# A change to a kernel

A Trainium2 kernel in raw Bass. Each change is traced through the code before it is run; then its result is given, and at the end why.

## The inputs

From the reference program:

~~~python
kernel_name = 'mk_rec_standalone_d1_rec_r8_06926e'
_drawn_inputs = setup_inputs
def setup_inputs(seed: int=0):
    np.random.seed(seed)
    _w = jnp.asarray
    def _rec_inputs():
        import jax
        import jax.numpy as jnp
        _rk = jax.random.key(seed)
        r_inputs = -0.000292821 + 1.00034 * jax.random.normal(jax.random.fold_in(_rk, 1), (1024, 32, 64), jnp.float32)
        return r_inputs
    r_inputs = _rec_inputs()
    def _L0_rec_setup():
        import jax, jax.numpy as jnp
        import numpy as np
        B, F_SIZE, DIM = (256, 32, 64)
        LAYER_SIZES = (128, 128)
        def _cin_forward(inputs, Ws, bs):
            batch, _, dim = inputs.shape
            x0 = inputs
            h = inputs
            finals = []
            n_layers = len(Ws)
            for i in range(n_layers):
                H = h.shape[1]
                M = x0.shape[1]
                z = jnp.einsum('bhd,bmd->bhmd', h, x0).reshape(batch, H * M, dim)
                out = jnp.einsum('bcd,oc->bod', z, Ws[i]) + bs[i][None, :, None]
                out = jax.nn.relu(out)
                size = Ws[i].shape[0]
                if i != n_layers - 1:
                    h = out[:, :size // 2, :]
                    finals.append(out[:, size // 2:, :])
                else:
                    finals.append(out)
            result = jnp.concatenate(finals, axis=1)
            return jnp.sum(result, axis=-1)
        key = jax.random.key(seed)
        k1, k2, k3 = jax.random.split(key, 3)
        inputs = jax.random.normal(k1, (B, F_SIZE, DIM), dtype=jnp.float32)
        W0 = jax.random.normal(k2, (128, F_SIZE * F_SIZE), dtype=jnp.float32) * 0.03
        b0 = jnp.zeros((128,), dtype=jnp.float32)
        W1 = jax.random.normal(k3, (128, 64 * F_SIZE), dtype=jnp.float32) * 0.03
        b1 = jnp.zeros((128,), dtype=jnp.float32)
        return {'inputs': inputs, 'W0': W0, 'b0': b0, 'W1': W1, 'b1': b1}
    _L0_rec_all = _L0_rec_setup()
    _L0_rec_in = {k: v for k, v in _L0_rec_all.items() if k in ('W0', 'b0', 'W1', 'b1')}
    del _L0_rec_all
    return {'r_inputs': r_inputs, 'L0_rec_W0': _L0_rec_in['W0'], 'L0_rec_b0': _L0_rec_in['b0'], 'L0_rec_W1': _L0_rec_in['W1'], 'L0_rec_b1': _L0_rec_in['b1']}
def setup_inputs(seed=0):
    import zlib
    import numpy as np
    out = dict(_drawn_inputs(seed))
    spreads = {'L0_rec_b0': (0.0, 0.1), 'L0_rec_b1': (0.0, 0.1)}
    factors = {}
    for name, (base, spread) in spreads.items():
        noise = np.random.default_rng([zlib.crc32(name.encode()), seed]).standard_normal(out[name].shape)
        drawn = base * np.exp(spread * noise) if base else spread * noise
        out[name] = jnp.asarray(drawn.astype(out[name].dtype))
    for name, factor in factors.items():
        out[name] = (out[name] * factor).astype(out[name].dtype)
    return out
~~~

## The kernel

This version passes the check below.

~~~python
from contextlib import ExitStack
import concourse.bass as bass
from concourse import mybir
F32 = mybir.dt.float32
F32R = mybir.dt.float32r
ALU = mybir.AluOpType
ACT = mybir.ActivationFunctionType
AX_X = mybir.AxisListType.X
P = 128
N = 512
H = 64
DIM = 64
BPC = N // DIM
BODY = 4
LEAD = 3
RING = 4
GPC = 5
SLABS = (4, 4, 4, 4, 3)
BY_POOL = (3, 3, 3, 3, 1)
BY_DVE = (0, 0, 0, 0, 1)
SPLIT = tuple(p + d for p, d in zip(BY_POOL, BY_DVE))
assert SPLIT[0:4] == (3, 3, 3, 3)
PAIRS = 40
COPY1, COPY2, COPY3 = [(0, 0, 40)], [(40, 0, 24), (104, 24, 16)], [(64, 0, 40)]
def past(count, n):
    return not isinstance(count, int) or count >= n
def build(nc, fields, spread, w0, w0swap, w1, takes, b0, b1, outT):
    S = fields.shape[1]
    CHUNKS = S // N
    BATCH = S // DIM
    assert CHUNKS % BODY == 0 and (BODY * GPC) % RING == 0
    with ExitStack() as ctx:
        def sb(name, shape, dt=F32):
            return ctx.enter_context(nc.sbuf_tensor(name, shape, dt))
        def ps(name, shape):
            return ctx.enter_context(nc.psum_tensor(name, shape, F32))
        def sem(name):
            return ctx.enter_context(nc.semaphore(name))
        qv = sb("qv", [P, BODY, 5, N])
        au = sb("au", [P, 2, 2, N])
        z = sb("z", [P, RING, 4, N])
        zh = sb("zh", [P, RING, 4, N], F32R)
        zl = sb("zl", [P, RING, 4, N], F32R)
        pair_h = sb("pair_h", [P, 2, N], F32R)
        pair_l = sb("pair_l", [P, N], F32R)
        staged_w1 = z[:, RING - 2].rearrange("p s n -> p (s n)").rearrange("p (s o) -> p s o", o=P)
        staged = z[:, RING - 1].rearrange("p s n -> p (s n)").rearrange("p (s o) -> p s o", o=P)
        staged_w0, staged_w0swap = staged[:, 0:5], staged[:, 5:10]
        w0f = sb("w0f", [P, 5, P])
        w0h = sb("w0h", [P, 5, P], F32R)
        w0l = sb("w0l", [P, 5, P], F32R)
        wuv_low = sb("wuv_low", [P, P])
        wuv = sb("wuv", [P, P], F32R)
        w1f = sb("w1f", [P, 4, P])
        w1h = sb("w1h", [P, 16, P], F32R)
        w1l = sb("w1l", [P, 16, P], F32R)
        takes_sb = sb("takes_sb", [P, 2])
        b0_sb = sb("b0_sb", [P, 1])
        b1_sb = sb("b1_sb", [P, 1])
        h = sb("h", [H, 2, N])
        p_sb = sb("p_sb", [P, 2, 4, N])
        r1 = sb("r1", [P, N])
        sum0 = sb("sum0", [P, BATCH + BODY * BPC])
        sum1 = sb("sum1", [P, BATCH])
        p_ps = ps("p_ps", [P, 4, N])
        au_ps = ps("au_ps", [P, 2, N])
        out0 = ps("out0", [P, N])
        out1 = ps("out1", [P, N])
        w0_loaded = sem("w0_loaded")
        w1_loaded = sem("w1_loaded")
        qv_loaded = [sem(f"qv_loaded{s}") for s in range(BODY)]
        au_loaded = [sem(f"au_loaded{s}") for s in range(BODY)]
        w0f_ready = sem("w0f_ready")
        w0h_ready = sem("w0h_ready")
        w0l_ready = sem("w0l_ready")
        w1h_ready = sem("w1h_ready")
        w1l_ready = sem("w1l_ready")
        au_ready = sem("au_ready")
        z_ready = sem("z_ready")
        zh_ready = sem("zh_ready")
        zl_pool_ready = sem("zl_pool_ready")
        zl_dve_ready = sem("zl_dve_ready")
        pair_ready = sem("pair_ready")
        pair_h_ready = sem("pair_h_ready")
        pair_l_ready = sem("pair_l_ready")
        group_done = sem("group_done")
        layer0_done = sem("layer0_done")
        h_ready = sem("h_ready")
        p_spread = [sem(f"p_spread{s}") for s in range(2)]
        p_ready = sem("p_ready")
        r1_ready = sem("r1_ready")
        sum0_ready = sem("sum0_ready")
        sum1_ready = sem("sum1_ready")
        stored = sem("stored")
        block = ctx.enter_context(nc.Block())
        def is_last(c, n=1):
            return isinstance(c, int) and c >= CHUNKS - n
        def leads(c):
            return LEAD + (min(c, CHUNKS - LEAD) if isinstance(c, int) else c)
        def group1(c, j):
            return 4 * c + leads(c) + j
        def slot1(c, k, j):
            return (group1(c, j) if isinstance(c, int) else k * GPC + LEAD + j) % RING
        def group0(c):
            return c if isinstance(c, int) and c < LEAD else c * GPC + 4 - 4 * LEAD
        def slot0(c, k):
            return (group0(c) if isinstance(c, int) else k * GPC + 4 - 4 * LEAD) % RING
        def among1(c, j, slabs):
            has = [n > 0 for n in slabs]
            return leads(c) * has[4] + c * sum(has[:4]) + sum(has[:j + 1])
        def among0(c, slabs):
            has = [n > 0 for n in slabs]
            return (c + 1) * has[4] + (0 if isinstance(c, int) and c < LEAD else (c + 1 - LEAD) * sum(has[:4]))
        def run(eng, chunk):
            for k in range(BODY):
                chunk(k, k)
            with eng.Fori(BODY, CHUNKS - BODY, BODY) as base:
                for k in range(BODY):
                    chunk(base + k, k)
            for k in range(BODY):
                chunk(CHUNKS - BODY + k, k)
        def next_(k, n=1):
            return (k + n) % BODY
        @block.sync
        def _(sp):
            def load(c, k):
                if past(c, 2):
                    sp.wait_ge(au_ready, c - 1)
                sp.dma_start(au[:, k % 2], spread[0:2, :, bass.ds(c * N, N)].rearrange("a p n -> p a n")).then_inc(au_loaded[k], 16)
                if past(c, BODY):
                    sp.wait_ge(z_ready, (c - BODY) * GPC + LEAD + 4)
                sp.dma_start(qv[:, k, 0:4], bass.AP(fields.tensor, c * N, [[0, 16], [4 * S, 8], [S, 4], [1, N]])).then_inc(qv_loaded[k], 16)
                sp.dma_start(qv[:, k, 4], spread[2, :, bass.ds(c * N, N)]).then_inc(qv_loaded[k], 16)
            def spread_h(c, k):
                sp.wait_ge(h_ready, c + 1)
                for i in range(4):
                    sp.dma_start(p_sb[:, k % 2, i], h[i:H:4, k % 2].unsqueeze(1).to_broadcast([H // 4, 8, N])).then_inc(p_spread[k % 2], 16)
            def chunk(c, k):
                load(c, k)
                if past(c, 1):
                    spread_h(c - 1, next_(k, -1))
            sp.dma_start(staged_w0, w0).then_inc(w0_loaded, 16)
            sp.dma_start(staged_w0swap, w0swap).then_inc(w0_loaded, 16)
            run(sp, chunk)
            spread_h(CHUNKS - 1, BODY - 1)
            sp.wait_ge(sum0_ready, CHUNKS)
            sp.wait_ge(sum1_ready, CHUNKS)
            sp.dma_start(outT[0:64, :], sum0[H:P, 0:BATCH]).then_inc(stored, 16)
            sp.dma_start(outT[64:192, :], sum1[:, :]).then_inc(stored, 16)
            sp.wait_ge(stored, 32)
        @block.scalar
        def _(act):
            act.dma_start(takes_sb[:], takes).then_inc(w0_loaded, 16)
            act.dma_start(b0_sb[:], b0).then_inc(w0_loaded, 16)
            def fetch(c, k):
                act.wait_ge(au_loaded[k], 16 * (c // BODY + 1))
                if past(c, 1):
                    act.wait_ge(pair_l_ready, 2 * c)
                nc.scalar.activation(au_ps[:], au[:, k % 2], ACT.Copy).then_inc(au_ready, 1)
            def high(j, group, slot):
                if SPLIT[j]:
                    act.wait_ge(z_ready, group + 1)
                    nc.scalar.activation(zh[:, slot, 0:SPLIT[j]], z[:, slot, 0:SPLIT[j]], ACT.Copy).then_inc(zh_ready, 1)
            def high_pair(c):
                act.wait_ge(pair_ready, c + 1)
                if past(c, 1):
                    act.wait_ge(layer0_done, c)
                nc.scalar.activation(pair_h[:], au_ps[:], ACT.Copy).then_inc(pair_h_ready, 1)
            def relu_h(c, k):
                act.wait_ge(layer0_done, c + 1)
                nc.scalar.activation(h[:, k % 2], out0[0:H], ACT.Relu, bias=b0_sb[0:H]).then_inc(h_ready, 1)
            def fetch_p(c, k):
                act.wait_ge(p_spread[k % 2], 4 * 16 * (c // 2 + 1))
                if past(c, 1):
                    act.wait_ge(z_ready, group1(c - 1, 3) + 1)
                nc.scalar.activation(p_ps[:], p_sb[:, k % 2], ACT.Copy).then_inc(p_ready, 1)
            def sums0(c):
                for b in range(BPC):
                    row = out0[H:P, b * DIM:(b + 1) * DIM]
                    last = nc.scalar.activation(row, row, ACT.Relu, bias=b0_sb[H:P],
                                                accum_out=sum0[H:P, bass.ds(c * BPC + b, 1)])
                last.then_inc(sum0_ready, 1)
            def relu1(c):
                act.wait_ge(group_done, group1(c, 3) + 1)
                if past(c, 1):
                    act.wait_ge(sum1_ready, c)
                nc.scalar.activation(r1[:], out1[:], ACT.Relu, bias=b1_sb[:]).then_inc(r1_ready, 1)
            fetch(0, 0)
            act.wait_ge(w0f_ready, 1)
            nc.scalar.activation(w0h[:], w0f[:], ACT.Copy).then_inc(w0h_ready, 1)
            high(4, group0(0), slot0(0, 0))
            high_pair(0)
            act.wait_ge(w1_loaded, 3 * 16)
            nc.scalar.activation(w1h[:], staged_w1, ACT.Copy).then_inc(w1h_ready, 1)
            fetch(1, 1)
            high(4, group0(1), slot0(1, 1))
            relu_h(0, 0)
            sums0(0)
            high_pair(1)
            fetch_p(0, 0)
            fetch(2, 2)
            high(4, group0(2), slot0(2, 2))
            relu_h(1, 1)
            sums0(1)
            high_pair(2)
            def chunk(c, k):
                high(0, group1(c, 0), slot1(c, k, 0))
                if past(c, 1):
                    relu1(c - 1)
                high(1, group1(c, 1), slot1(c, k, 1))
                if not is_last(c, 2):
                    relu_h(c + 2, next_(k, 2))
                high(2, group1(c, 2), slot1(c, k, 2))
                if not is_last(c, LEAD):
                    fetch(c + LEAD, next_(k, LEAD))
                if not is_last(c, 2):
                    sums0(c + 2)
                if not is_last(c):
                    fetch_p(c + 1, next_(k))
                high(3, group1(c, 3), slot1(c, k, 3))
                if not is_last(c, LEAD):
                    high(4, group0(c + LEAD), slot0(c + LEAD, next_(k, LEAD)))
                    high_pair(c + LEAD)
            run(act, chunk)
            relu1(CHUNKS - 1)
        @block.gpsimd
        def _(pool):
            for dst, src in ((staged_w1, w1), (b1_sb[:], b1), (w1f[:], w1.rearrange("p (j i) o -> p j i o", i=4)[:, :, 3])):
                pool.dma_start(dst, src).then_inc(w1_loaded, 16)
            def low(j, highs, slot):
                if BY_POOL[j]:
                    pool.wait_ge(zh_ready, highs)
                    nc.gpsimd.tensor_tensor(zl[:, slot, 0:BY_POOL[j]], z[:, slot, 0:BY_POOL[j]],
                                            zh[:, slot, 0:BY_POOL[j]].bitcast(F32), ALU.subtract).then_inc(zl_pool_ready, 1)
            low(4, among0(0, SPLIT), slot0(0, 0))
            low(4, among0(1, SPLIT), slot0(1, 1))
            low(4, among0(2, SPLIT), slot0(2, 2))
            def chunk(c, k):
                for j in range(4):
                    low(j, among1(c, j, SPLIT), slot1(c, k, j))
                if not is_last(c, LEAD):
                    low(4, among0(c + LEAD, SPLIT), slot0(c + LEAD, next_(k, LEAD)))
            run(pool, chunk)
        @block.vector
        def _(dve):
            def products0(c, k):
                slot = slot0(c, k)
                dve.wait_ge(qv_loaded[k], 2 * 16 * (c // BODY + 1))
                dve.wait_ge(au_ready, c + 1)
                if past(c, LEAD):
                    dve.wait_ge(group_done, group0(c) - RING + 1)
                nc.vector.tensor_tensor(z[:, slot, 0:3], au_ps[:, 0].unsqueeze(1).to_broadcast([P, 3, N]), qv[:, k, 0:3], ALU.mult).then_inc(z_ready, 1)
            def products_pair(c, k):
                dve.wait_ge(z_ready, group0(c) + 1)
                nc.vector.tensor_tensor(au_ps[:], au_ps[:], qv[:, k, 3:5], ALU.mult).then_inc(pair_ready, 1)
            def products1(c, k, j):
                slot = slot1(c, k, j)
                if j == 0:
                    dve.wait_ge(p_ready, c + 1)
                if past(group1(c, j), RING):
                    dve.wait_ge(group_done, group1(c, j) - RING + 1)
                nc.vector.tensor_tensor(z[:, slot], p_ps[:], qv[:, k, j].unsqueeze(1).to_broadcast([P, 4, N]), ALU.mult).then_inc(z_ready, 1)
            def low(j, highs, slot):
                if BY_DVE[j]:
                    dve.wait_ge(zh_ready, highs)
                    some = slice(BY_POOL[j], SPLIT[j])
                    nc.vector.tensor_tensor(zl[:, slot, some], z[:, slot, some], zh[:, slot, some].bitcast(F32), ALU.subtract).then_inc(zl_dve_ready, 1)
            def low_pair(c):
                dve.wait_ge(pair_h_ready, c + 1)
                nc.vector.tensor_tensor(pair_h[64:64 + PAIRS, 1], au_ps[64:64 + PAIRS, 1], pair_h[64:64 + PAIRS, 1].bitcast(F32), ALU.subtract).then_inc(pair_l_ready, 1)
                nc.vector.tensor_tensor(pair_l[:], au_ps[:, 0], pair_h[:, 0].bitcast(F32), ALU.subtract).then_inc(pair_l_ready, 1)
            def sums1(c):
                dve.wait_ge(r1_ready, c + 1)
                nc.vector.tensor_reduce(sum1[:, bass.ds(c * BPC, BPC)], r1[:].rearrange("p (b d) -> p b d", d=DIM), AX_X, ALU.add).then_inc(sum1_ready, 1)
            dve.wait_ge(w0_loaded, 4 * 16)
            nc.vector.tensor_tensor(w0f[:], staged_w0, staged_w0swap, ALU.add).then_inc(w0f_ready, 1)
            products0(0, 0)
            products_pair(0, 0)
            dve.wait_ge(w0h_ready, 1)
            nc.vector.tensor_tensor(w0l[:], w0f[:], w0h[:].bitcast(F32), ALU.subtract).then_inc(w0l_ready, 1)
            dve.wait_ge(w0l_ready, 1)
            nc.vector.tensor_scalar(wuv_low[:], w0l[:, 4].bitcast(F32), takes_sb[:, 1:2], None, ALU.mult).then_inc(w0l_ready, 1)
            dve.wait_ge(w0l_ready, 2)
            nc.vector.scalar_tensor_tensor(wuv[:], w0h[:, 4].bitcast(F32), takes_sb[:, 0:1], wuv_low[:], ALU.mult, ALU.add).then_inc(w0l_ready, 1)
            low(4, among0(0, SPLIT), slot0(0, 0))
            low_pair(0)
            products0(1, 1)
            products_pair(1, 1)
            low(4, among0(1, SPLIT), slot0(1, 1))
            low_pair(1)
            dve.wait_ge(w1h_ready, 1)
            nc.vector.tensor_tensor(w1l[:], staged_w1, w1h[:].bitcast(F32), ALU.subtract).then_inc(w1l_ready, 1)
            dve.wait_ge(w1l_ready, 1)
            products0(2, 2)
            products_pair(2, 2)
            def chunk(c, k):
                products1(c, k, 0)
                if not is_last(c, 2):
                    low(4, among0(c + 2, SPLIT), slot0(c + 2, next_(k, 2)))
                    low_pair(c + 2)
                products1(c, k, 1)
                low(0, among1(c, 0, SPLIT), slot1(c, k, 0))
                products1(c, k, 2)
                low(1, among1(c, 1, SPLIT), slot1(c, k, 1))
                products1(c, k, 3)
                low(2, among1(c, 2, SPLIT), slot1(c, k, 2))
                if past(c, 1):
                    sums1(c - 1)
                if not is_last(c, LEAD):
                    products0(c + LEAD, next_(k, LEAD))
                    products_pair(c + LEAD, next_(k, LEAD))
                low(3, among1(c, 3, SPLIT), slot1(c, k, 3))
            run(dve, chunk)
            sums1(CHUNKS - 1)
        @block.tensor
        def _(pe):
            def contract(out, slot, j, among, opens, closes, wf, wh, wl):
                if SPLIT[j]:
                    pe.wait_ge(zh_ready, among(SPLIT))
                for n in range(SPLIT[j]):
                    nc.tensor.matmul(out, wh(n), zh[:, slot, n], start=opens and n == 0, stop=False)
                    last = nc.tensor.matmul(out, wl(n), zh[:, slot, n], start=False, stop=False)
                for n in range(SPLIT[j], SLABS[j]):
                    last = nc.tensor.matmul(out, wf(n), z[:, slot, n], start=opens and n == 0, stop=closes and n == 3 and not SPLIT[j])
                if BY_DVE[j]:
                    pe.wait_ge(zl_dve_ready, among(BY_DVE))
                if BY_POOL[j]:
                    pe.wait_ge(zl_pool_ready, among(BY_POOL))
                for n in range(SPLIT[j]):
                    last = nc.tensor.matmul(out, wh(n), zl[:, slot, n], start=False, stop=closes and n == SPLIT[j] - 1)
                last.then_inc(group_done, 1)
            def contract0(c, k):
                if past(c, 1):
                    pe.wait_ge(h_ready, c)
                    pe.wait_ge(sum0_ready, c)
                pe.wait_ge(z_ready, group0(c) + 1)
                contract(out0[:], slot0(c, k), 4, lambda slabs: among0(c, slabs), True, False,
                         lambda n: w0f[:, n], lambda n: w0h[:, n], lambda n: w0l[:, n])
                pe.wait_ge(pair_h_ready, c + 1)
                nc.tensor.matmul(out0[:], w0h[:, 3], pair_h[:, 0], start=False, stop=False)
                nc.tensor.matmul(out0[:], w0l[:, 3], pair_h[:, 0], start=False, stop=False)
                pe.wait_ge(pair_l_ready, 2 * (c + 1))
                nc.tensor.matmul(out0[:], w0h[:, 3], pair_l[:], start=False, stop=False)
                nc.tensor.matmul(out0[:], wuv[:], pair_h[:, 1], start=False, stop=True).then_inc(layer0_done, 1)
            def contract1(c, k, j):
                if j == 0 and past(c, 1):
                    pe.wait_ge(r1_ready, c)
                pe.wait_ge(z_ready, group1(c, j) + 1)
                contract(out1[:], slot1(c, k, j), j, lambda slabs: among1(c, j, slabs), j == 0, j == 3,
                         lambda n: w1f[:, j], lambda n: w1h[:, 4 * j + n], lambda n: w1l[:, 4 * j + n])
            pe.wait_ge(w0h_ready, 1)
            pe.wait_ge(w0l_ready, 3)
            contract0(0, 0)
            contract0(1, 1)
            contract0(2, 2)
            pe.wait_ge(w1_loaded, 3 * 16)
            pe.wait_ge(w1h_ready, 1)
            pe.wait_ge(w1l_ready, 1)
            def chunk(c, k):
                contract1(c, k, 0)
                contract1(c, k, 1)
                contract1(c, k, 2)
                contract1(c, k, 3)
                if not is_last(c, LEAD):
                    contract0(c + LEAD, next_(k, LEAD))
            run(pe, chunk)
def kernel(r_inputs, L0_rec_W0, L0_rec_b0, L0_rec_W1, L0_rec_b1):
    import numpy as np
    import concourse.bacc as bacc
    from concourse.bass_utils import run_bass_kernel_spmd
    x = np.asarray(r_inputs)
    B, M, D = x.shape
    fields = np.ascontiguousarray(np.transpose(x, (1, 0, 2))).reshape(M, B * D)
    pairs = np.array([(4 * k + i, 4 * k + j) for k in range(4) for i in range(4) for j in range(i, 4)])
    s, i, mb = (t.reshape(-1) for t in np.meshgrid(np.arange(4), np.arange(4), np.arange(8), indexing="ij"))
    block = np.where(s < 3, (mb + s + 1) % 8, 4 + mb % 4)
    fa = (4 * block + i)[:, None]
    fq = 4 * mb[:, None] + np.arange(4)[None, :]
    w0t = np.concatenate([np.asarray(L0_rec_W0).T, np.zeros((1, 128), np.float32)], axis=0)
    uv = np.zeros((P, 2), int)
    rows = np.full((P, 5), 1024)
    swapped = np.full((P, 5), 1024)
    rows[:, 0:4] = fa * 32 + fq
    swapped[:, 0:4] = np.where(block[:, None] != mb[:, None], fq * 32 + fa, 1024)
    takes = np.zeros((P, 2), np.float32)
    for part, copy in ((0, COPY1), (1, COPY2), (0, COPY3)):
        for first, pair, n in copy:
            u, v = pairs[pair:pair + n, 0], pairs[pair:pair + n, 1]
            uv[first:first + n] = pairs[pair:pair + n]
            rows[first:first + n, 4] = u * 32 + v
            swapped[first:first + n, 4] = np.where(u != v, v * 32 + u, 1024)
            takes[first:first + n, part] = 1
    w1 = np.asarray(L0_rec_W1).reshape(128, 16, 4, 8, 4).transpose(1, 3, 4, 2, 0).reshape(128, 16, 128)
    spread = fields[np.stack([fa[:, 0], uv[:, 0], uv[:, 1]])]
    arrays = {"fields": fields, "spread": spread, "w0": w0t[rows], "w0swap": w0t[swapped], "w1": w1, "takes": takes,
              "b0": np.asarray(L0_rec_b0).reshape(128, 1), "b1": np.asarray(L0_rec_b1).reshape(128, 1)}
    arrays = {name: np.ascontiguousarray(a) for name, a in arrays.items()}
    nc = bacc.Bacc("TRN2", target_bir_lowering=False, num_devices=1)
    args = [nc.dram_tensor(name, a.shape, mybir.dt.from_np(a.dtype), kind="ExternalInput").ap() for name, a in arrays.items()]
    outT = nc.dram_tensor("outT", (192, B), F32, kind="ExternalOutput").ap()
    build(nc, *args, outT)
    res = run_bass_kernel_spmd(nc, [arrays], core_ids=[0])
    return np.ascontiguousarray(res.results[0]["outT"].T)
~~~

## The check

Each version is built for the chip and then run in the instruction-level simulator with its race detector on. The run must end, and the outputs must be finite and agree with the reference within bounds. A version can fail by a data race, a semaphore race, a deadlock, NaN or inf, wrong values, a read of memory that it has not written, or a refusal by the build. The simulator fills memory that was never written with NaN and refuses most reads of bytes that still belong to an earlier tile.

## Change 1, to the kernel above

~~~diff
--- before.py
+++ after.py
@@ -15,11 +15,9 @@
 LEAD = 3
 RING = 4
 GPC = 5
-SLABS = (4, 4, 4, 4, 3)
-BY_POOL = (3, 3, 3, 3, 1)
-BY_DVE = (0, 0, 0, 0, 1)
-SPLIT = tuple(p + d for p, d in zip(BY_POOL, BY_DVE))
-assert SPLIT[0:4] == (3, 3, 3, 3)
+SPLIT1 = 3
+SPLIT0 = 1
+assert LEAD < BODY and BODY % RING == 0
 PAIRS = 40
 COPY1, COPY2, COPY3 = [(0, 0, 40)], [(40, 0, 24), (104, 24, 16)], [(64, 0, 40)]
 def past(count, n):
@@ -28,7 +26,7 @@
     S = fields.shape[1]
     CHUNKS = S // N
     BATCH = S // DIM
-    assert CHUNKS % BODY == 0 and (BODY * GPC) % RING == 0
+    assert CHUNKS % BODY == 0
     with ExitStack() as ctx:
         def sb(name, shape, dt=F32):
             return ctx.enter_context(nc.sbuf_tensor(name, shape, dt))
@@ -39,11 +37,14 @@
         qv = sb("qv", [P, BODY, 5, N])
         au = sb("au", [P, 2, 2, N])
         z = sb("z", [P, RING, 4, N])
-        zh = sb("zh", [P, RING, 4, N], F32R)
-        zl = sb("zl", [P, RING, 4, N], F32R)
+        zh = sb("zh", [P, RING, SPLIT1, N], F32R)
+        zl = sb("zl", [P, RING, SPLIT1, N], F32R)
         pair_h = sb("pair_h", [P, 2, N], F32R)
         pair_l = sb("pair_l", [P, N], F32R)
-        staged_w1 = z[:, RING - 2].rearrange("p s n -> p (s n)").rearrange("p (s o) -> p s o", o=P)
+        h = sb("h", [H, N])
+        p_sb = sb("p_sb", [P, 4, N])
+        r1 = sb("r1", [P, N])
+        staged_w1 = p_sb[:].rearrange("p i n -> p (i n)").rearrange("p (s o) -> p s o", o=P)
         staged = z[:, RING - 1].rearrange("p s n -> p (s n)").rearrange("p (s o) -> p s o", o=P)
         staged_w0, staged_w0swap = staged[:, 0:5], staged[:, 5:10]
         w0f = sb("w0f", [P, 5, P])
@@ -57,9 +58,6 @@
         takes_sb = sb("takes_sb", [P, 2])
         b0_sb = sb("b0_sb", [P, 1])
         b1_sb = sb("b1_sb", [P, 1])
-        h = sb("h", [H, 2, N])
-        p_sb = sb("p_sb", [P, 2, 4, N])
-        r1 = sb("r1", [P, N])
         sum0 = sb("sum0", [P, BATCH + BODY * BPC])
         sum1 = sb("sum1", [P, BATCH])
         p_ps = ps("p_ps", [P, 4, N])
@@ -78,15 +76,15 @@
         au_ready = sem("au_ready")
         z_ready = sem("z_ready")
         zh_ready = sem("zh_ready")
-        zl_pool_ready = sem("zl_pool_ready")
-        zl_dve_ready = sem("zl_dve_ready")
+        zl1_ready = sem("zl1_ready")
+        zl0_ready = sem("zl0_ready")
         pair_ready = sem("pair_ready")
         pair_h_ready = sem("pair_h_ready")
         pair_l_ready = sem("pair_l_ready")
         group_done = sem("group_done")
         layer0_done = sem("layer0_done")
         h_ready = sem("h_ready")
-        p_spread = [sem(f"p_spread{s}") for s in range(2)]
+        p_spread = sem("p_spread")
         p_ready = sem("p_ready")
         r1_ready = sem("r1_ready")
         sum0_ready = sem("sum0_ready")
@@ -105,12 +103,6 @@
             return c if isinstance(c, int) and c < LEAD else c * GPC + 4 - 4 * LEAD
         def slot0(c, k):
             return (group0(c) if isinstance(c, int) else k * GPC + 4 - 4 * LEAD) % RING
-        def among1(c, j, slabs):
-            has = [n > 0 for n in slabs]
-            return leads(c) * has[4] + c * sum(has[:4]) + sum(has[:j + 1])
-        def among0(c, slabs):
-            has = [n > 0 for n in slabs]
-            return (c + 1) * has[4] + (0 if isinstance(c, int) and c < LEAD else (c + 1 - LEAD) * sum(has[:4]))
         def run(eng, chunk):
             for k in range(BODY):
                 chunk(k, k)
@@ -123,26 +115,36 @@
             return (k + n) % BODY
         @block.sync
         def _(sp):
-            def load(c, k):
+            def load_au(c, k):
                 if past(c, 2):
                     sp.wait_ge(au_ready, c - 1)
                 sp.dma_start(au[:, k % 2], spread[0:2, :, bass.ds(c * N, N)].rearrange("a p n -> p a n")).then_inc(au_loaded[k], 16)
+            def load_qv(c, k):
                 if past(c, BODY):
                     sp.wait_ge(z_ready, (c - BODY) * GPC + LEAD + 4)
                 sp.dma_start(qv[:, k, 0:4], bass.AP(fields.tensor, c * N, [[0, 16], [4 * S, 8], [S, 4], [1, N]])).then_inc(qv_loaded[k], 16)
                 sp.dma_start(qv[:, k, 4], spread[2, :, bass.ds(c * N, N)]).then_inc(qv_loaded[k], 16)
-            def spread_h(c, k):
+            def spread_h(c):
                 sp.wait_ge(h_ready, c + 1)
                 for i in range(4):
-                    sp.dma_start(p_sb[:, k % 2, i], h[i:H:4, k % 2].unsqueeze(1).to_broadcast([H // 4, 8, N])).then_inc(p_spread[k % 2], 16)
+                    sp.dma_start(p_sb[:, i], h[i:H:4].unsqueeze(1).to_broadcast([H // 4, 8, N])).then_inc(p_spread, 16)
             def chunk(c, k):
-                load(c, k)
-                if past(c, 1):
-                    spread_h(c - 1, next_(k, -1))
+                if not is_last(c):
+                    load_au(c + 1, next_(k))
+                if not past(c, LEAD):
+                    load_qv(c, k)
+                if isinstance(c, int) and c == 2:
+                    sp.wait_ge(w1l_ready, 1)
+                if past(c, 2):
+                    spread_h(c - 2)
+                if past(c, LEAD):
+                    load_qv(c, k)
             sp.dma_start(staged_w0, w0).then_inc(w0_loaded, 16)
             sp.dma_start(staged_w0swap, w0swap).then_inc(w0_loaded, 16)
+            load_au(0, 0)
             run(sp, chunk)
-            spread_h(CHUNKS - 1, BODY - 1)
+            spread_h(CHUNKS - 2)
+            spread_h(CHUNKS - 1)
             sp.wait_ge(sum0_ready, CHUNKS)
             sp.wait_ge(sum1_ready, CHUNKS)
             sp.dma_start(outT[0:64, :], sum0[H:P, 0:BATCH]).then_inc(stored, 16)
@@ -157,24 +159,30 @@
                 if past(c, 1):
                     act.wait_ge(pair_l_ready, 2 * c)
                 nc.scalar.activation(au_ps[:], au[:, k % 2], ACT.Copy).then_inc(au_ready, 1)
-            def high(j, group, slot):
-                if SPLIT[j]:
-                    act.wait_ge(z_ready, group + 1)
-                    nc.scalar.activation(zh[:, slot, 0:SPLIT[j]], z[:, slot, 0:SPLIT[j]], ACT.Copy).then_inc(zh_ready, 1)
+            def high(group, slot, split):
+                act.wait_ge(z_ready, group + 1)
+                nc.scalar.activation(zh[:, slot, 0:split], z[:, slot, 0:split], ACT.Copy).then_inc(zh_ready, 1)
+            def high1(c, k, i):
+                high(group1(c, i), slot1(c, k, i), SPLIT1)
+            def high0(c, k):
+                high(group0(c), slot0(c, k), SPLIT0)
             def high_pair(c):
                 act.wait_ge(pair_ready, c + 1)
                 if past(c, 1):
                     act.wait_ge(layer0_done, c)
                 nc.scalar.activation(pair_h[:], au_ps[:], ACT.Copy).then_inc(pair_h_ready, 1)
-            def relu_h(c, k):
+            def relu_h(c):
                 act.wait_ge(layer0_done, c + 1)
-                nc.scalar.activation(h[:, k % 2], out0[0:H], ACT.Relu, bias=b0_sb[0:H]).then_inc(h_ready, 1)
-            def fetch_p(c, k):
-                act.wait_ge(p_spread[k % 2], 4 * 16 * (c // 2 + 1))
-                if past(c, 1):
-                    act.wait_ge(z_ready, group1(c - 1, 3) + 1)
-                nc.scalar.activation(p_ps[:], p_sb[:, k % 2], ACT.Copy).then_inc(p_ready, 1)
+                nc.scalar.activation(h[:], out0[0:H], ACT.Relu, bias=b0_sb[0:H]).then_inc(h_ready, 1)
+            def fetch_p(c, half):
+                if half == 0:
+                    act.wait_ge(p_spread, 4 * 16 * (c + 1))
+                if past(c, 1):
+                    act.wait_ge(z_ready, group1(c - 1, 2 * half + 1) + 1)
+                some = slice(2 * half, 2 * half + 2)
+                nc.scalar.activation(p_ps[:, some], p_sb[:, some], ACT.Copy).then_inc(p_ready, 1)
             def sums0(c):
+                act.wait_ge(layer0_done, c + 1)
                 for b in range(BPC):
                     row = out0[H:P, b * DIM:(b + 1) * DIM]
                     last = nc.scalar.activation(row, row, ACT.Relu, bias=b0_sb[H:P],
@@ -188,58 +196,52 @@
             fetch(0, 0)
             act.wait_ge(w0f_ready, 1)
             nc.scalar.activation(w0h[:], w0f[:], ACT.Copy).then_inc(w0h_ready, 1)
-            high(4, group0(0), slot0(0, 0))
+            high0(0, 0)
             high_pair(0)
             act.wait_ge(w1_loaded, 3 * 16)
             nc.scalar.activation(w1h[:], staged_w1, ACT.Copy).then_inc(w1h_ready, 1)
             fetch(1, 1)
-            high(4, group0(1), slot0(1, 1))
-            relu_h(0, 0)
+            high0(1, 1)
+            relu_h(0)
             sums0(0)
             high_pair(1)
+            fetch(2, 2)
+            high0(2, 2)
             fetch_p(0, 0)
-            fetch(2, 2)
-            high(4, group0(2), slot0(2, 2))
-            relu_h(1, 1)
+            fetch_p(0, 1)
+            relu_h(1)
             sums0(1)
             high_pair(2)
             def chunk(c, k):
-                high(0, group1(c, 0), slot1(c, k, 0))
-                if past(c, 1):
-                    relu1(c - 1)
-                high(1, group1(c, 1), slot1(c, k, 1))
-                if not is_last(c, 2):
-                    relu_h(c + 2, next_(k, 2))
-                high(2, group1(c, 2), slot1(c, k, 2))
+                high1(c, k, 0)
                 if not is_last(c, LEAD):
                     fetch(c + LEAD, next_(k, LEAD))
+                if past(c, 1):
+                    relu1(c - 1)
+                high1(c, k, 1)
                 if not is_last(c, 2):
                     sums0(c + 2)
+                high1(c, k, 2)
+                if not is_last(c, 2):
+                    relu_h(c + 2)
+                high1(c, k, 3)
                 if not is_last(c):
-                    fetch_p(c + 1, next_(k))
-                high(3, group1(c, 3), slot1(c, k, 3))
+                    fetch_p(c + 1, 0)
+                    fetch_p(c + 1, 1)
                 if not is_last(c, LEAD):
-                    high(4, group0(c + LEAD), slot0(c + LEAD, next_(k, LEAD)))
+                    high0(c + LEAD, next_(k, LEAD))
                     high_pair(c + LEAD)
             run(act, chunk)
             relu1(CHUNKS - 1)
         @block.gpsimd
         def _(pool):
-            for dst, src in ((staged_w1, w1), (b1_sb[:], b1), (w1f[:], w1.rearrange("p (j i) o -> p j i o", i=4)[:, :, 3])):
+            for dst, src in ((staged_w1, w1), (b1_sb[:], b1), (w1f[:], w1.rearrange("p (i j) o -> p i j o", i=4)[:, :, 3])):
                 pool.dma_start(dst, src).then_inc(w1_loaded, 16)
-            def low(j, highs, slot):
-                if BY_POOL[j]:
-                    pool.wait_ge(zh_ready, highs)
-                    nc.gpsimd.tensor_tensor(zl[:, slot, 0:BY_POOL[j]], z[:, slot, 0:BY_POOL[j]],
-                                            zh[:, slot, 0:BY_POOL[j]].bitcast(F32), ALU.subtract).then_inc(zl_pool_ready, 1)
-            low(4, among0(0, SPLIT), slot0(0, 0))
-            low(4, among0(1, SPLIT), slot0(1, 1))
-            low(4, among0(2, SPLIT), slot0(2, 2))
             def chunk(c, k):
-                for j in range(4):
-                    low(j, among1(c, j, SPLIT), slot1(c, k, j))
-                if not is_last(c, LEAD):
-                    low(4, among0(c + LEAD, SPLIT), slot0(c + LEAD, next_(k, LEAD)))
+                for i in range(4):
+                    slot = slot1(c, k, i)
+                    pool.wait_ge(zh_ready, group1(c, i) + 1)
+                    nc.gpsimd.tensor_tensor(zl[:, slot], z[:, slot, 0:SPLIT1], zh[:, slot].bitcast(F32), ALU.subtract).then_inc(zl1_ready, 1)
             run(pool, chunk)
         @block.vector
         def _(dve):
@@ -253,18 +255,17 @@
             def products_pair(c, k):
                 dve.wait_ge(z_ready, group0(c) + 1)
                 nc.vector.tensor_tensor(au_ps[:], au_ps[:], qv[:, k, 3:5], ALU.mult).then_inc(pair_ready, 1)
-            def products1(c, k, j):
-                slot = slot1(c, k, j)
-                if j == 0:
-                    dve.wait_ge(p_ready, c + 1)
-                if past(group1(c, j), RING):
-                    dve.wait_ge(group_done, group1(c, j) - RING + 1)
-                nc.vector.tensor_tensor(z[:, slot], p_ps[:], qv[:, k, j].unsqueeze(1).to_broadcast([P, 4, N]), ALU.mult).then_inc(z_ready, 1)
-            def low(j, highs, slot):
-                if BY_DVE[j]:
-                    dve.wait_ge(zh_ready, highs)
-                    some = slice(BY_POOL[j], SPLIT[j])
-                    nc.vector.tensor_tensor(zl[:, slot, some], z[:, slot, some], zh[:, slot, some].bitcast(F32), ALU.subtract).then_inc(zl_dve_ready, 1)
+            def products1(c, k, i):
+                slot = slot1(c, k, i)
+                if i % 2 == 0:
+                    dve.wait_ge(p_ready, 2 * c + i // 2 + 1)
+                if past(group1(c, i), RING):
+                    dve.wait_ge(group_done, group1(c, i) - RING + 1)
+                nc.vector.tensor_tensor(z[:, slot], p_ps[:, i].unsqueeze(1).to_broadcast([P, 4, N]), qv[:, k, 0:4], ALU.mult).then_inc(z_ready, 1)
+            def low0(c, k):
+                slot = slot0(c, k)
+                dve.wait_ge(zh_ready, group0(c) + 1)
+                nc.vector.tensor_tensor(zl[:, slot, 0:SPLIT0], z[:, slot, 0:SPLIT0], zh[:, slot, 0:SPLIT0].bitcast(F32), ALU.subtract).then_inc(zl0_ready, 1)
             def low_pair(c):
                 dve.wait_ge(pair_h_ready, c + 1)
                 nc.vector.tensor_tensor(pair_h[64:64 + PAIRS, 1], au_ps[64:64 + PAIRS, 1], pair_h[64:64 + PAIRS, 1].bitcast(F32), ALU.subtract).then_inc(pair_l_ready, 1)
@@ -282,87 +283,92 @@
             nc.vector.tensor_scalar(wuv_low[:], w0l[:, 4].bitcast(F32), takes_sb[:, 1:2], None, ALU.mult).then_inc(w0l_ready, 1)
             dve.wait_ge(w0l_ready, 2)
             nc.vector.scalar_tensor_tensor(wuv[:], w0h[:, 4].bitcast(F32), takes_sb[:, 0:1], wuv_low[:], ALU.mult, ALU.add).then_inc(w0l_ready, 1)
-            low(4, among0(0, SPLIT), slot0(0, 0))
+            low0(0, 0)
             low_pair(0)
             products0(1, 1)
             products_pair(1, 1)
-            low(4, among0(1, SPLIT), slot0(1, 1))
+            low0(1, 1)
             low_pair(1)
+            products0(2, 2)
+            products_pair(2, 2)
             dve.wait_ge(w1h_ready, 1)
             nc.vector.tensor_tensor(w1l[:], staged_w1, w1h[:].bitcast(F32), ALU.subtract).then_inc(w1l_ready, 1)
-            dve.wait_ge(w1l_ready, 1)
-            products0(2, 2)
-            products_pair(2, 2)
             def chunk(c, k):
                 products1(c, k, 0)
                 if not is_last(c, 2):
-                    low(4, among0(c + 2, SPLIT), slot0(c + 2, next_(k, 2)))
+                    low0(c + 2, next_(k, 2))
                     low_pair(c + 2)
                 products1(c, k, 1)
-                low(0, among1(c, 0, SPLIT), slot1(c, k, 0))
                 products1(c, k, 2)
-                low(1, among1(c, 1, SPLIT), slot1(c, k, 1))
                 products1(c, k, 3)
-                low(2, among1(c, 2, SPLIT), slot1(c, k, 2))
                 if past(c, 1):
                     sums1(c - 1)
                 if not is_last(c, LEAD):
                     products0(c + LEAD, next_(k, LEAD))
                     products_pair(c + LEAD, next_(k, LEAD))
-                low(3, among1(c, 3, SPLIT), slot1(c, k, 3))
             run(dve, chunk)
             sums1(CHUNKS - 1)
         @block.tensor
         def _(pe):
-            def contract(out, slot, j, among, opens, closes, wf, wh, wl):
-                if SPLIT[j]:
-                    pe.wait_ge(zh_ready, among(SPLIT))
-                for n in range(SPLIT[j]):
-                    nc.tensor.matmul(out, wh(n), zh[:, slot, n], start=opens and n == 0, stop=False)
-                    last = nc.tensor.matmul(out, wl(n), zh[:, slot, n], start=False, stop=False)
-                for n in range(SPLIT[j], SLABS[j]):
-                    last = nc.tensor.matmul(out, wf(n), z[:, slot, n], start=opens and n == 0, stop=closes and n == 3 and not SPLIT[j])
-                if BY_DVE[j]:
-                    pe.wait_ge(zl_dve_ready, among(BY_DVE))
-                if BY_POOL[j]:
-                    pe.wait_ge(zl_pool_ready, among(BY_POOL))
-                for n in range(SPLIT[j]):
-                    last = nc.tensor.matmul(out, wh(n), zl[:, slot, n], start=False, stop=closes and n == SPLIT[j] - 1)
+            def contract1(c, k, i):
+                slot = slot1(c, k, i)
+                if i == 0 and past(c, 1):
+                    pe.wait_ge(r1_ready, c)
+                pe.wait_ge(zh_ready, group1(c, i) + 1)
+                for j in range(SPLIT1):
+                    nc.tensor.matmul(out1[:], w1h[:, 4 * i + j], zh[:, slot, j], start=i == 0 and j == 0, stop=False)
+                    nc.tensor.matmul(out1[:], w1l[:, 4 * i + j], zh[:, slot, j], start=False, stop=False)
+                nc.tensor.matmul(out1[:], w1f[:, i], z[:, slot, 3], start=False, stop=False)
+            def contract1_low(c, k, i):
+                slot = slot1(c, k, i)
+                pe.wait_ge(zl1_ready, 4 * c + i + 1)
+                for j in range(SPLIT1):
+                    last = nc.tensor.matmul(out1[:], w1h[:, 4 * i + j], zl[:, slot, j], start=False, stop=i == 3 and j == SPLIT1 - 1)
                 last.then_inc(group_done, 1)
             def contract0(c, k):
+                slot = slot0(c, k)
                 if past(c, 1):
                     pe.wait_ge(h_ready, c)
                     pe.wait_ge(sum0_ready, c)
-                pe.wait_ge(z_ready, group0(c) + 1)
-                contract(out0[:], slot0(c, k), 4, lambda slabs: among0(c, slabs), True, False,
-                         lambda n: w0f[:, n], lambda n: w0h[:, n], lambda n: w0l[:, n])
+                pe.wait_ge(zh_ready, group0(c) + 1)
+                for j in range(SPLIT0):
+                    nc.tensor.matmul(out0[:], w0h[:, j], zh[:, slot, j], start=j == 0, stop=False)
+                    nc.tensor.matmul(out0[:], w0l[:, j], zh[:, slot, j], start=False, stop=False)
+                for j in range(SPLIT0, 3):
+                    nc.tensor.matmul(out0[:], w0f[:, j], z[:, slot, j], start=False, stop=False)
+            def contract0_rest(c, k):
+                slot = slot0(c, k)
                 pe.wait_ge(pair_h_ready, c + 1)
                 nc.tensor.matmul(out0[:], w0h[:, 3], pair_h[:, 0], start=False, stop=False)
                 nc.tensor.matmul(out0[:], w0l[:, 3], pair_h[:, 0], start=False, stop=False)
+                pe.wait_ge(zl0_ready, c + 1)
+                for j in range(SPLIT0):
+                    last = nc.tensor.matmul(out0[:], w0h[:, j], zl[:, slot, j], start=False, stop=False)
+                last.then_inc(group_done, 1)
                 pe.wait_ge(pair_l_ready, 2 * (c + 1))
                 nc.tensor.matmul(out0[:], w0h[:, 3], pair_l[:], start=False, stop=False)
                 nc.tensor.matmul(out0[:], wuv[:], pair_h[:, 1], start=False, stop=True).then_inc(layer0_done, 1)
-            def contract1(c, k, j):
-                if j == 0 and past(c, 1):
-                    pe.wait_ge(r1_ready, c)
-                pe.wait_ge(z_ready, group1(c, j) + 1)
-                contract(out1[:], slot1(c, k, j), j, lambda slabs: among1(c, j, slabs), j == 0, j == 3,
-                         lambda n: w1f[:, j], lambda n: w1h[:, 4 * j + n], lambda n: w1l[:, 4 * j + n])
             pe.wait_ge(w0h_ready, 1)
             pe.wait_ge(w0l_ready, 3)
-            contract0(0, 0)
-            contract0(1, 1)
-            contract0(2, 2)
+            for c in range(LEAD):
+                contract0(c, c)
+                contract0_rest(c, c)
             pe.wait_ge(w1_loaded, 3 * 16)
             pe.wait_ge(w1h_ready, 1)
             pe.wait_ge(w1l_ready, 1)
             def chunk(c, k):
                 contract1(c, k, 0)
                 contract1(c, k, 1)
+                contract1_low(c, k, 0)
                 contract1(c, k, 2)
+                contract1_low(c, k, 1)
                 contract1(c, k, 3)
+                contract1_low(c, k, 2)
                 if not is_last(c, LEAD):
                     contract0(c + LEAD, next_(k, LEAD))
+                contract1_low(c, k, 3)
+                if not is_last(c, LEAD):
+                    contract0_rest(c + LEAD, next_(k, LEAD))
             run(pe, chunk)
 def kernel(r_inputs, L0_rec_W0, L0_rec_b0, L0_rec_W1, L0_rec_b1):
     import numpy as np
@@ -390,7 +396,7 @@
             rows[first:first + n, 4] = u * 32 + v
             swapped[first:first + n, 4] = np.where(u != v, v * 32 + u, 1024)
             takes[first:first + n, part] = 1
-    w1 = np.asarray(L0_rec_W1).reshape(128, 16, 4, 8, 4).transpose(1, 3, 4, 2, 0).reshape(128, 16, 128)
+    w1 = np.asarray(L0_rec_W1).reshape(128, 16, 4, 8, 4).transpose(1, 3, 2, 4, 0).reshape(128, 16, 128)
     spread = fields[np.stack([fa[:, 0], uv[:, 0], uv[:, 1]])]
     arrays = {"fields": fields, "spread": spread, "w0": w0t[rows], "w0swap": w0t[swapped], "w1": w1, "takes": takes,
               "b0": np.asarray(L0_rec_b0).reshape(128, 1), "b1": np.asarray(L0_rec_b1).reshape(128, 1)}
~~~

### Trace

1. Hunks in order, with no judgement.
 - Constants: `SLABS`, `BY_POOL`, `BY_DVE` become `SPLIT1 = 3`, `SPLIT0 = 1`; the asserts change.
 - `zh` and `zl` shrink to 3 slabs. `h` goes from [H,2,N] to [H,N] and `p_sb` from [P,2,4,N] to [P,4,N]. `staged_w1` moves from z slot 2 to `p_sb`.
 - Semaphores: `zl1_ready` and `zl0_ready` replace the pool and DVE ones; the two `p_spread` become one.
 - Sync: load split into `load_au` (one chunk ahead) and `load_qv`; `spread_h(c - 2)`; a wait on `w1l_ready`.
 - Scalar: `high1`/`high0`, `fetch_p` in halves, a new order within the chunk.
 - Pool: layer 1 lows only. Vector: `products1` broadcasts `p_ps[:, i]` against `qv[:, k, 0:4]`; `low0`.
 - Tensor: lows delayed by one group; `contract0_rest`. Host: w1 transpose order.

2. w1 layout. The host slab index is now 4*i + j, with h row 4a+i and field 4mb+j. `products1(i)` fills slab j of z with p_i times qv_j, and PE uses `w1h[:, 4 * i + j]`. `w1f` takes `"p (i j) o -> p i j o"` at j = 3, which PE pairs with `z[:, slot, 3]`. The values agree.

3. Ring counts. z groups run 0,1,2 for layer 0, then 3..6 for chunk 0, then 7 = `group0(3)` = 15+4-12. ACT's highs run in the same order, so `zh_ready` at group + 1 is exact. PE increments `group_done` in the order low 0, 1, 2, 3, then `contract0_rest`, again group order. Before overwriting group g, DVE waits for `group_done` at g-3, meaning group g-4 has finished all its matmuls, zl included. In a middle chunk `products1(c,3)` needs group0(c+2), finished in PE's chunk c-1; `products0(c+3)` needs group1(c,0), released by `contract1_low(c, k, 0)`. The slots z, zh and zl are ordered. Symbolic slots are also right, since 20 is a multiple of 4.

4. `staged_w1` in `p_sb`. It is read by ACT (w1h) and by DVE (w1l, after `w1h_ready`). The first overwrite is `spread_h(0)` in SP's chunk 2, behind `sp.wait_ge(w1l_ready, 1)`. DVE issues w1l after `products_pair(2, 2)`, which needs `fetch(2, 2)` and qv 2. `load_qv(2)` precedes that wait on SP, and ACT's `fetch(2, 2)` now precedes `fetch_p(0, 0)`. There is neither a cycle nor an overwrite here.

5. Deadlock in the steady state. ACT's `fetch_p(c+1)` needs `spread_h(c+1)`, which SP issues in its chunk c+3 after `load_au(c+4)`; that waits for `au_ready` c+3, the `fetch(c+2)` of ACT's chunk c-1. `load_qv(c+3)` waits for `products1(c-1,3)`. `contract0(c+3)` waits for `h_ready` c+3 from `relu_h(c+2)`, placed before `high1(c,3)`. All point backwards; no cycle appears. The tail calls `spread_h(126)` and `spread_h(127)` and completes the count.

6. PSUM. `fetch_p(c+1, 0)` writes banks 0 and 1 of `p_ps` after `z_ready` for `products1(c,1)`; half 1 waits for `products1(c,3)`. DVE waits for `p_ready` at 2c+1 and 2c+2, so each half is ready before its read. `sums0(c+2)` now precedes `relu_h(c+2)`, with its own `layer0_done` wait; PE waits for both `h_ready` and `sum0_ready` before reopening out0. These close.

7. Is the single `h` safe? Writer: `relu_h(c)`, whose only wait is `act.wait_ge(layer0_done, c + 1)`. Reader: the four DMAs of `spread_h(c)`, behind `sp.wait_ge(h_ready, c + 1)`. A new write of h must follow completion of the previous spread, visible as `p_spread`, which ACT waits on only in `fetch_p`.
 - Write 1: the prologue runs `fetch_p(0, 0)` (wait 64) before `relu_h(1)`. `spread_h(1)` cannot start before `h_ready` 2, so 64 means all of spread 0 landed. Safe.
 - Write 2: ACT's chunk 0 runs `relu_h(2)` and only later `fetch_p(1, 0)`, which waits for 128. `spread_h(1)` starts once `h_ready` is 2 and reads h.

8. Could another wait order spread 1 before `relu_h(2)`? ACT first passes `high1(0,0..2)` (z_ready 4, 5, 6), `fetch(3)` (`au_loaded[3]` from SP's chunk 2, issued before `spread_h(1)` in chunk 3; `pair_l_ready` 6) and `layer0_done` 3. Those z groups need `p_ready` 1 and 2, from `fetch_p(0)`, and `group_done` up to 2. `layer0_done` 3 comes from `contract0_rest(2)`, whose PE predecessors waited for `h_ready` 2, the relu and not the DMA. Nothing reaches `p_spread` 128. So the write of h by `relu_h(2)` and the DMA reads of `spread_h(1)` are unordered. The same holds in a middle chunk: `relu_h(c+2)` against `spread_h(c+1)`.

9. Is the single `p_sb` safe? `spread_h(2)` waits for `h_ready` 3, which is `relu_h(2)`, issued by ACT before `fetch_p(1, 0)` and `fetch_p(1, 1)` read `p_sb`. SP's other waits in front are `au_ready` 4 (`fetch(3)`, earlier in ACT's chunk 0), while `load_qv(3)` has none. So the write of `p_sb` is unordered with the read by `fetch_p(1)`. In a middle chunk `load_qv(c+3)` waits only for `products1(c-1,3)`, which again implies nothing about `fetch_p(c+1)`. The removed second halves of `h` and `p_sb` had covered exactly this distance of two.

10. `p_spread` as one semaphore: `spread_h(2)` may be in flight while `fetch_p(1, 0)` waits for 128, so its increments could help meet that wait. The Trainium skill's DMA page warns that two DMAs in flight on one semaphore can satisfy a wait early, since each of up to 16 engines adds its own increment. This is a second kind of fault, but it needs `spread_h(2)`, which starts only after the `relu_h(2)` of step 8.

11. Remaining: `load_au(c+1)` waits for `au_ready` c, so the buffer of chunk c-1 has been fetched; fine. `load_qv(c)` waits for `products1(c-4,3)`, the last reader of all of qv; fine. Every SBUF change shrinks or is neutral.

12. Weighing. Earliest on every schedule is the unordered pair on `h`: `relu_h(2)` in ACT's chunk 0 against `spread_h(1)`'s reads. The `p_sb` pair follows, and the mixed `p_spread` increments come later. Values may happen to be right in time, but the race detector should report the missing order. The forecast is a data race.

Verdict before the run: it fails with a data race (chance of passing: 4 in 100).

### Result

The version failed with a data race.

~~~text
RaceCondition: Single-core race (core 0)
WRITE(h) without proper synchronization with prior op READ(h) that updates p_spread to 80, but this WRITE only waited on p_spread >= 64. The prior op is SDMA packets on HWDGE queue of SP (qSPDynamicHW) engines 0,1,2,3,4,5,6,7,8,9,10,11,12,13,14,15 (#17 on engine 0).
Prior Instruction I-75 :  SP DMACopy wait:S[h_ready]>=2 out=[dt.float32@p_sb_set:[[2048, 128], [1, 1], [1, 512]]] in=[dt.float32@h_set:[[2048, 16], [0, 8], [1, 512]]] queue=qSPDynamicHW mode=Copy oob_is_err=True cce_op=AluOpType.bypass single_packet=False ant_dge_precooked=False  update:S[p_spread]+=16
Current Instruction I-323 : ACT Activation wait:S[layer0_done]>=3 out=[dt.float32@h_set:[[512, 64], [1, 512]]] in=[dt.float32@out0_set:[[512, 64], [1, 512]], dt.float32@b0_sb_set:[[1, 64], [1, 1]], 1, 0] func=ActivationFunctionType.Relu  update:S[h_ready]++1
~~~

## Trying a fix

Steps 7 and 8 found this: I-75 is the first DMA of `spread_h(1)`, raising `p_spread` from 64 to 80; I-323 is `relu_h(2)`, covered only to 64. The repair must also close the `p_sb` pair of step 9 and the mixed counts of step 10, so `relu_h(c + 2)` goes behind both halves of `fetch_p(c + 1)`.

~~~diff
--- before.py
+++ after.py
@@ -223,10 +223,10 @@
                     sums0(c + 2)
                 high1(c, k, 2)
-                if not is_last(c, 2):
-                    relu_h(c + 2)
                 high1(c, k, 3)
                 if not is_last(c):
                     fetch_p(c + 1, 0)
                     fetch_p(c + 1, 1)
+                if not is_last(c, 2):
+                    relu_h(c + 2)
                 if not is_last(c, LEAD):
                     high0(c + LEAD, next_(k, LEAD))
~~~

`fetch_p(c + 1, 0)` waits for all of `spread_h(c + 1)` before h is rewritten. `spread_h(c + 2)` then starts only after both reads of `p_sb`, and its increments follow the counted ones. The new risk is a cycle: `contract0(c + 3)` waits longer for `h_ready`, but both `fetch_p` calls need only SP's `spread_h(c + 1)` and `products1(c, 3)`, neither behind that matmul. No count or space changes. A hidden fault elsewhere remains the main doubt. Chance of passing: 90 in 100.

The patched version passed the check.

The run confirms that the patched version ends with right values and no reported race; it was not run on a chip. The patch cures the fault: `h` and `p_sb` stay single. It gives up `relu_h(c + 2)` running while `spread_h(c + 1)` is in flight. A `p_spread` wait alone in front of `relu_h` would order `h` but leave the `p_sb` pair open; moving both `fetch_p` calls ahead of `relu_h` instead would give the same order of the three; that was not run.

## Why change 1 failed

The rule is in the code, and the Trainium skill's DMA page supports it: only the full semaphore count shows that a DMA is done. In the first kernel `relu_h(c + 2)` wrote the half of `h` that spread c had read, already awaited by `fetch_p(c, k)`, and `spread_h(c + 2)` wrote the half of `p_sb` that `fetch_p(c, k)` had read.

On a chip the overwrite would also be unordered; whether values would go wrong in a run is not run.

The trace in hindsight. Steps 7 and 8 decided it: ACT's order holds no wait ahead of `relu_h(2)` that reaches spread 1, and the message confirms that pair.

The second fault, on `p_sb` in step 9, follows from the code, but the message does not name it. The patched version orders it too, because `h_ready` for `spread_h(c + 2)` now comes after both reads of `p_sb`. The mixed `p_spread` count of step 10 is also absent there: `spread_h(c + 2)` can start only after ACT's wait for spread c+1 has passed. Neither was shown by a run on its own.

To carry over. When a double buffer is made single, check that each rewrite is ordered after the latest reads of it, not only after those one chunk before. Where DMAs read it, their full completion count shows this, waited for by the engine that rewrites it or reaching that engine through a chain of other waits.
